# A change to a kernel

A Trainium2 kernel in raw Bass. Each change is traced through the code before it is run; then its result is given, and at the end why.

## The inputs

From the reference program:

~~~python
kernel_name = 'mk_early_fusion_d1_tok_img512_r4_6033d2'
~~~

The reference program's inputs, by name, type and shape:

~~~text
x: float32 [64, 3, 224, 224]
txt: float32 [64, 128, 128]
L0_tok_W: float32 [128, 2352]
L0_tok_b: float32 [128]
L0_tok_class_token: float32 [1, 128]
L0_tok_pos_embed: float32 [65, 128]
L0_attn_W_qkv: float32 [128, 256]
L0_attn_gn_qkv_scale: float32 [256]
L0_attn_gn_qkv_bias: float32 [256]
L0_attn_rel_emb: float32 [32, 511]
L0_attn_gn_out_scale: float32 [128]
L0_attn_gn_out_bias: float32 [128]
L0_ffn_Wg: float32 [128, 8]
L0_ffn_W1: float32 [8, 128, 512]
L0_ffn_b1: float32 [8, 512]
L0_ffn_W2: float32 [8, 512, 128]
L0_ffn_b2: float32 [8, 128]
~~~

## The kernel

This version passes the check below. Parts that the changes do not touch are left out, as marked.

~~~python
from contextlib import ExitStack
import concourse.bass as bass
from concourse import mybir
F32 = mybir.dt.float32
F32R = mybir.dt.float32r
BF16 = mybir.dt.bfloat16
ACT = mybir.ActivationFunctionType
ALU = mybir.AluOpType
AX = mybir.AxisListType.X
P = 128
B, C_IN, IMG = 64, 3, 224
NP_, PATCH = 8, 28
NPATCH = NP_ * NP_
ROWS = C_IN * PATCH
TXT = 128
L = 1 + NPATCH + TXT
PAIRS = B // 2
T2 = 2 * L
H, HD, DK = 8, 16, 8
BH = 2 * H
OCT = 25
LP = 8 * OCT
RW = 2 * L - 1
GRP = 4
NG = (OCT + GRP - 1) // GRP
JC = [(0, 128), (128, L - 128)]
E, FF = 8, 512
NF = E * FF // P
RING = 8
LAG = 4
SUM_LAG = 2
GT = [(0, 97), (97, 97), (194, 96), (290, 96)]
GO = [0, 97, L, L + 96]
GW = 97
LN_EPS, GN_EPS = 1e-5, 1e-4
NB0 = 4
NT0 = B // NB0
QS0 = PATCH // 4
CO = {}
_at = 0
for _n, _w in (("ident", P), ("ones", P), ("cen", P), ("g8", P), ("g4", P), ("head", 2 * P), ("mask_bh", BH), ("mask_r", 8), ("mask_q", 8), ("place", HD + HD + HD)):
    CO[_n] = (_at, _w)
    _at += _w
NCONST = _at
EARLY = "txt mean1 var1 bc1 proj gmean gvar gaff nqk nv".split()
OUTPUT = "w2t ot otr ocopy".split()
SCHEDULE = (
    "c c am0 vt hkeep qs0 qs1 c qs2 c qs3 log0 am1 qs4 log1 log2 txt am2 log3 log4 am3 log5 log6 log7 log8 log9 log10 mean1 log11 var1 log12 tr0 c bc1 inv tr1 rel0 c tr2 rel1 tr3 rel2 tr4 rel3 tr5 rel4 tr6 rel5 rel6 c proj pv0 gmean rec0 pv1 rec1 gvar place0 c place1 c omean c gaff ovar c c c c c nqk c c oaff c c onorm c oh2 c c mean2 c c var2 top c gate c c gate2 nv c c bcast w2t w2t xin w2t a w2t ot a a otr hres ocopy"
).split()
AHEAD = SCHEDULE.count("a")
assert SCHEDULE.count("c") + AHEAD == NF and SCHEDULE.count("w2t") == LAG and AHEAD <= LAG
FILLS = (OCT + 1) // 2
QS = (0, 5, 10, 15, 20, OCT)
AM = (0, 7, 13, 19, OCT)
LOGS = 4
def piece_of(cuts, i):
    o = min(2 * i + 1, OCT - 1)
    return sum(o >= c for c in cuts[1:])
def is_first(t):
    return isinstance(t, int) and t == 0
def resident(nc, ctx):
    sb = lambda n, s: ctx.enter_context(nc.sbuf_tensor(n, s, F32))
    return dict(
        con=sb("con", [P, NCONST]),
        wq_z=sb("wq_z", [P, H * DK]),
        wk_z=sb("wk_z", [P, H * DK]),
        wv_s=sb("wv_s", [P, P]),
        vec=sb("vec", [P, 16]),
        pos_s=sb("pos_s", [P, 1 + NPATCH]),
        wg_s=sb("wg_s", [P, E]),
        b1_s=sb("b1_s", [P, NF]),
        b2_s=sb("b2_s", [P, E]),
        rv=sb("rv", [P, (LP + P) * HD]),
        w2_s=sb("w2_s", [P, NF, P]),
        rw=sb("rw", [P, RW]),
        rv_in=ctx.enter_context(nc.semaphore("rv_in")),
        w2_in=ctx.enter_context(nc.semaphore("w2_in")),
        const_in=ctx.enter_context(nc.semaphore("const_in")))
N_CONST = 16 * (13 + 8)
def patch_embed(nc, a, tok_scratch, R):
    with ExitStack() as ctx:
        sb = lambda n, s, d=F32: ctx.enter_context(nc.sbuf_tensor(n, s, d))
        sem = lambda n: ctx.enter_context(nc.semaphore(n))
# ... lines 84 to 88 left out
        ps = [ctx.enter_context(nc.psum_tensor(f"tok_ps{i}", [P, 512], F32)) for i in range(2)]
# ... lines 90 to 94 left out
        HALF = PATCH // 2
        X_ALL = 16 * C_IN * NB0
        def load(sp, i, slot):
            for b in range(NB0):
                for c in range(C_IN):
                    src = a["x"][bass.ds(i * NB0 + b, 1), c, :, :].rearrange("b (y r) w -> r (b y) w", r=PATCH)
                    dst = xt[c * PATCH:(c + 1) * PATCH, slot, b * NP_ * IMG:(b + 1) * NP_ * IMG]
                    sp.dma_start(dst.rearrange("r (y w) -> r y w", w=IMG), src).then_inc(x_in[slot], 16)
        def steps(slot, s0, s1):
            return xt[:, slot, :].rearrange("p (n s) -> p s n", s=PATCH)[:, s0:s1, :]
        @block.sync
        def _(sp):
            load(sp, 0, 0)
            sp.wait_ge(wt_zeroed, 1)
            sp.dma_start(wt[0:ROWS, :, :], a["w_tok"]).then_inc(w_in, 16)
            load(sp, 1, 1)
            with sp.Fori(0, NT0 // 2 - 1) as k:
                for slot in range(2):
                    sp.wait_ge(act_packed, k * 4 + 2 * slot + 2)
                    sp.wait_ge(dve_packed, k * 4 + 2 * slot + 2)
                    load(sp, k * 2 + 2 + slot, slot)
            sp.dma_start(R["rv"][:, :], a["rel_v"]).then_inc(R["rv_in"], 16)
            sp.dma_start(R["w2_s"][:, :, :], a["w2"]).then_inc(R["w2_in"], 16)
        @block.gpsimd
        def _(pool):
            nc.gpsimd.memset(wt[64:P, :, :], 0.0).then_inc(wt_zeroed, 1)
            nc.gpsimd.memset(xs[64:P, 1, :, :], 0.0).then_inc(zeroed, 1)
        @block.tensor
        def _(pe):
            pe.wait_ge(w_in, 16)
            with pe.Fori(0, NT0 // 2) as k:
                for slot in range(2):
                    pe.wait_ge(tok_copied, k * 2 + slot + 1)
                    for s in range(PATCH):
                        if s % QS0 == 0:
                            half, part = divmod(s // QS0, 2)
                            pe.wait_ge((act_packed, dve_packed)[half], k * 4 + 2 * slot + part + 1)
                        m = nc.tensor.matmul(ps[slot][:, 0:n], wt[:, s, :], xs[:, slot, s, :], start=(s == 0), stop=(s == PATCH - 1))
                    m.then_inc(x_used, 1)
        @block.scalar
        def _(act):
            vec = R["vec"]
            for dst, src in [(R["con"][:, :], a["consts"]), (R["wq_z"][:, :], a["wq"]), (R["wk_z"][:, :], a["wk"]),
# ... lines 138 to 140 left out
                             (R["b2_s"][:, :], a["b2"])]:
                act.dma_start(dst, src).then_inc(R["const_in"], 16)
            for r in range(8):
                c0 = 126 - r
                act.dma_start(R["rw"][r:P - 7 + r:8, :], a["rel_rev"][:, c0:c0 + RW]).then_inc(R["const_in"], 16)
            def pack(k, slot):
                act.wait_ge(x_used, k * 2 + slot + 1)
                act.wait_ge(x_in[slot], k * X_ALL + X_ALL)
                for s in (0, QS0):
                    nc.scalar.activation(xs[0:ROWS, slot, s:s + QS0, :], steps(slot, s, s + QS0), ACT.Copy).then_inc(act_packed, 1)
            def copy_tokens(k, slot):
                act.wait_ge(x_used, k * 2 + slot + 3)
                act.wait_ge(tok_out[slot], k * 16 + 16)
                nc.scalar.activation(tok[:, slot, :], ps[slot][:, 0:n], ACT.Copy).then_inc(tok_copied, 1)
                act.wait_ge(tok_copied, k * 2 + slot + 3)
                act.dma_start(tok_scratch[:, bass.ds(k * (2 * NB0) + slot * NB0, NB0), :],
                              tok[:, slot, :].rearrange("p (b n) -> p b n", b=NB0)).then_inc(tok_out[slot], 16)
# ... lines 158 to 171 left out
            nc.vector.memset(xs[64:P, 0, :, :], 0.0).then_inc(zeroed, 1)
            dve.sem_inc(tok_copied, 2)
            dve.sem_inc(x_used, 2)
            dve.wait_ge(zeroed, 2)
            for slot in range(2):
                dve.sem_inc(tok_out[slot], 16)
            with dve.Fori(0, NT0 // 2) as k:
                for slot in range(2):
                    dve.wait_ge(x_used, k * 2 + slot + 1)
                    dve.wait_ge(x_in[slot], k * X_ALL + X_ALL)
                    for s in (HALF, HALF + QS0):
                        nc.vector.tensor_copy(xs[0:ROWS, slot, s:s + QS0, :], steps(slot, s, s + QS0)).then_inc(dve_packed, 1)
def fused_block(nc, txt, w1, tok_scratch, u_scratch, out, R):
    with ExitStack() as ctx:
        sb = lambda n, s, d=F32: ctx.enter_context(nc.sbuf_tensor(n, s, d))
        sem = lambda n: ctx.enter_context(nc.semaphore(n))
        con, wq_z, wk_z, wv_s, vec, pos_s, wg_s, b1_s, b2_s, rv, w2_s, rw = (
            R[n] for n in "con wq_z wk_z wv_s vec pos_s wg_s b1_s b2_s rv w2_s rw".split())
        K = {n: con[:, a:a + w] for n, (a, w) in CO.items()}
        ident, ones, g8, g4 = K["ident"], K["ones"], K["g8"], K["g4"]
        b2x2 = sb("b2x2", [P, 1])
        half = sb("half", [P, 3])
        w1_hi = sb("w1_hi", [P, NF * P], F32R)
        w1_lo = sb("w1_lo", [P, NF * P], F32R)
        tok = sb("tok2", [P, 2, NPATCH])
        txt_s = sb("txt_s", [P, 2, P])
        h = sb("h", [P, 2, L])
        h2 = sb("h2", [P, T2])
        t1 = sb("t1", [P, 2 * LP])
        t2 = sb("t2", [P, 2 * LP])
        e1 = sb("e1", [P, 2 * LP])
        e2 = sb("e2", [P, 2 * LP])
        q_f, k_f = sb("q_f", [P, LP]), sb("k_f", [P, LP])
        st, st_o = sb("st", [P, 4, 6]), sb("st_o", [P, 2, 6])
# ... lines 206 to 208 left out
        a_rep = sb("a_rep", [P, BH, LP])
        a_bd = sb("a_bd", [P, OCT, BH, 8])
        mx = sb("mx", [P, 32])
        sm = sb("sm", [P, 2, 32])
        inv = sb("inv", [P, OCT, 8])
        lp = sb("lp", [P, OCT, L])
        pr = [sb(f"probs{c}", [P, OCT, BH, 8]) for c in range(2)]
        v_pad = [sb(f"v_pad{b}", [P, 2, H, 32]) for b in range(2)]
        top8 = sb("top8", [P, 4, 8])
        dl = sb("dl", [P, 8])
        wait_slot = sb("wait_slot", [P, 4])
        ep = sb("ep", [P, 8])
        rs1, rs2 = sb("rs1", [P, 4]), sb("rs2", [P, 4])
        x_hi = sb("x_hi", [P, T2], F32R)
        x_lo = sb("x_lo", [P, T2], F32R)
        ratio = sb("ratio", [P, T2])
        hres = sb("hres", [P, T2])
        gelu1 = sb("gelu1", [P, RING, T2])
        gelu2 = sb("gelu2", [P, RING, T2])
        o_s = sb("o_s", [P, 4, P])
        wm = lp[:, :, 0:P].rearrange("p o (b r) -> p o b r", r=8)
        w1_st = [x[:, :, :, :].rearrange("p a b c -> p (a b c)")[:, 0:4 * FF] for x in pr]
        bank = [ctx.enter_context(nc.psum_tensor(f"bank{i}", [P, 512], F32)) for i in range(8)]
        zb, yb, lg, pv, misc = bank[0:2], bank[2], bank[3:5], bank[5:7], bank[7]
        lt = bank[3:7]
        LN = {"1": (misc, e1, e2, rs1), "2": (pv[0], t1, t2, rs2)}
        names = """w1_in w1_hi_ready w1_split setup_dve setup_pool setup_act tok_in txt_t h_ready qk_ready v_ready
            bn mv_ready gmean gspread gvar gve grstd affine_part affine norm q_spread a_spread a_masked u_out log_ready max_done log_done
            vt v_copied tr_ready tr0_copied tr1_copied wm_done pv_done pv_ready inv_part inv_ready rec_done o_part obn omv omean ospread ovar ove orstd oaff_part oaffine
            onorm h2_ready logits top_done dl_ready e_ready e1_ready gap_ready p1_part p1_ready bcast_ready
            xp_done ffn_in xh_done gtmp otmp rel_ready z_ready z2_done g_done hres_done h_kept hs_done w2_done ot_ready o_t os_ready out_done""".split()
        S = {n: sem(n) for n in names}
        for n in ("const_in", "rv_in", "w2_in"):
            S[n] = R[n]
        for k in ("1", "2"):
            for n in ("mean", "delta", "square", "var", "vareps", "rstd", "rstd_bc", "x"):
                S[n + k] = sem(n + k)
        GS, GB, OS, OB, BT, CL = vec[:, 0:4], vec[:, 4:8], vec[:, 8:9], vec[:, 9:10], vec[:, 10:11], vec[:, 11:12]
        V2 = lambda t: t[:, 0:T2]
        block = ctx.enter_context(nc.Block())
        def turn(attend, mlp, end, n, late, early):
            f, ahead, w = AHEAD, 0, NF - LAG
            for s in SCHEDULE:
                if s == "c":
                    if n is not None:
                        mlp(f, n)
                    f += 1
                elif s == "a":
                    if late is not None:
                        mlp(ahead, late)
                    ahead += 1
                elif s in OUTPUT:
                    if n is not None:
                        end(s, n, w)
                    w += s == "w2t"
                elif s in EARLY:
                    if early is not None:
                        attend(s, early)
                elif late is not None:
                    attend(s, late)
        def turns(eng, attend, mlp, end, setup=lambda: None):
            for s in EARLY:
                attend(s, 0)
            setup()
            turn(attend, mlp, end, None, 0, 1)
            with eng.Fori(0, PAIRS - 2) as n:
                turn(attend, mlp, end, n, n + 1, n + 2)
            turn(attend, mlp, end, PAIRS - 2, PAIRS - 1, None)
            turn(attend, mlp, end, PAIRS - 1, None, None)
        def ring_wait(eng, sem_, f, n):
            eng.wait_ge(sem_, n * NF + f + 1)
        @block.sync
        def _(sp):
            def tokens(t, spread_free=lambda: None):
                sp.dma_start(tok[:, :, :], tok_scratch[:, bass.ds(t * 2, 2), :]).then_inc(S["tok_in"], 16)
                spread_free()
                sp.dma_start(txt_s[:, :, :], txt[bass.ds(t * 2, 2), :, :].rearrange("b t c -> t b c")).then_inc(S["tok_in"], 16)
            def spread(t):
                sp.wait_ge(S["norm"], t * 4 + 2)
                for src, x in enumerate((k_f, q_f)):
                    sp.dma_start(u_scratch[src, :, :, :].rearrange("d b i -> b d i"), x[:, :]).then_inc(S["u_out"], 16)
                sp.wait_ge(S["u_out"], t * 32 + 32)
                sp.dma_start(a_rep[:, :, :], u_scratch[:, :, :, :].rearrange("s d b i -> (s d) (b i)").unsqueeze(1)
                             .broadcast_to([2 * DK, 8, BH * LP])).then_inc(S["a_spread"], 16)
            def store(n):
                sp.wait_ge(S["os_ready"], n * 2 + 4)
                for k, (a, w) in enumerate(GT):
                    sp.dma_start(out[bass.ds(n * T2 + a, w), :], o_s[0:w, k, :]).then_inc(S["out_done"], 16)
            tokens(0)
            for piece in range(2):
                sp.dma_start(w1_st[piece].rearrange("d (e f) -> d e f", f=FF),
                             w1[4 * piece:4 * piece + 4, :, :].rearrange("e d f -> d e f")).then_inc(S["w1_in"], 16)
            for t in range(2):
                sp.wait_ge(S["h_ready"], t * 2 + 2)
                tokens(t + 1, lambda: sp.wait_ge(S["log_ready"], t * FILLS) if t else None)
                spread(t)
            with sp.Fori(0, PAIRS - 3) as n:
                sp.wait_ge(S["h_ready"], n * 2 + 6)
                tokens(n + 3, lambda: sp.wait_ge(S["log_ready"], n * FILLS + 2 * FILLS))
                spread(n + 2)
                store(n)
            sp.wait_ge(S["log_ready"], (PAIRS - 1) * FILLS)
            spread(PAIRS - 1)
            store(PAIRS - 3)
            store(PAIRS - 2)
            store(PAIRS - 1)
            sp.wait_ge(S["out_done"], 64 * PAIRS + 64)
        @block.tensor
        def _(pe):
            mm = nc.tensor.matmul
            def w2_step(f, n):
                if f == 0:
                    pe.wait_ge(S["os_ready"], n * 2 + 2)
                    pe.wait_ge(S["w2_in"], 16)
                pe.wait_ge(S["hs_done"], n * NF + f + 1 + RING)
                mm(yb[:, 0:T2], w2_s[:, f, :], gelu1[:, f % RING, :], start=(f == 0), stop=(f == NF - 1)).then_inc(S["w2_done"], 1)
            def mlp(f, n):
                if f == 0:
                    pe.wait_ge(S["xh_done"], n + 1)
                if f >= 2 or not is_first(n):
                    pe.wait_ge(S["g_done"], n * (2 * NF) + 2 * (f - 2) + 1)
                z = zb[f % 2][:, 0:T2]
                w = slice(f * P, (f + 1) * P)
                mm(z, w1_hi[:, w], x_hi[:, :], start=True, stop=False)
                mm(z, w1_lo[:, w], x_hi[:, :], start=False, stop=False)
                if f == 0:
                    pe.wait_ge(S["ffn_in"], n * 2 + 2)
                mm(z, w1_hi[:, w], x_lo[:, :], start=False, stop=True).then_inc(S["z_ready"], 1)
                if f >= LAG:
                    w2_step(f - LAG, n)
            def end(s, n, f):
                if s == "w2t":
                    w2_step(f, n)
                elif s == "otr":
                    pe.wait_ge(S["ot_ready"], n + 1)
                    for k, (a, w) in enumerate(GT):
                        i = nc.tensor.transpose(yb[0:w, k * P:(k + 1) * P], hres[:, a:a + w], ident)
                    i.then_inc(S["o_t"], 1)
            def mean_of(k, t):
                pe.wait_ge(S["h_ready" if k == "1" else "h2_ready"], t * 2 + 2)
                src = h[:, :, :].rearrange("p b l -> p (b l)") if k == "1" else h2[:, :]
                mm(LN[k][0][:, 0:T2], ones if k == "1" else K["cen"], src, start=True, stop=True).then_inc(S["mean" + k], 1)
            def var_of(k, t):
                ps, _, sq, _ = LN[k]
                pe.wait_ge(S["square" + k], t + 1)
                for i, a in enumerate(GO):
                    m = mm(ps[0:GW, i:i + 1], sq[:, a:a + GW], ones[:, 0:1], start=True, stop=True)
                m.then_inc(S["var" + k], 1)
                if k == "2":
                    for i, a in enumerate(GO):
                        m = mm(pv[1][0:GW, 8 * i:8 * i + 8], t1[:, a:a + GW], wg_s[:, :], start=True, stop=True)
                    m.then_inc(S["logits"], 1)
            def broadcast(ps, cols):
                for i, a in enumerate(GO):
                    m = mm(ps[:, a:a + GW], cols[0:GW, i:i + 1].broadcast_to([GW, P]), ident[0:GW, 0:GW],
                           start=True, stop=True)
                return m
            def transpose_v(t):
                pe.wait_ge(S["norm"], t * 4 + 4)
                for b in range(2):
                    for c, (j0, jn) in enumerate(JC):
                        i = nc.tensor.transpose(misc[0:jn, (2 * b + c) * P:(2 * b + c + 1) * P],
                                                e2[:, b * L + j0:b * L + j0 + jn], ident)
                i.then_inc(S["vt"], 1)
            def attend(s, t):
                if s == "txt":
                    pe.wait_ge(S["tok_in"], t * 32 + 32)
                    if not is_first(t):
                        pe.wait_ge(S["v_copied"], t * 4)
                    for b in range(2):
                        i = nc.tensor.transpose(misc[:, b * P:(b + 1) * P], txt_s[:, b, :], ident)
                    i.then_inc(S["txt_t"], 1)
                elif s in ("mean1", "mean2"):
# ... lines 382 to 384 left out
                elif s == "bc1":
                    pe.wait_ge(S["rstd1"], t + 1)
                    broadcast(misc, rs1).then_inc(S["rstd_bc1"], 1)
                elif s == "proj":
                    pe.wait_ge(S["x1"], t + 1)
# ... lines 390 to 393 left out
                    i.then_inc(S["qk_ready"], 1)
                    mm(lg[0][:, 0:T2], wv_s[:, :], V2(e2), start=True, stop=True).then_inc(S["v_ready"], 1)
                elif s == "gmean":
                    pe.wait_ge(S["mv_ready"], t * 4 + 4)
                    mm(lg[1][:, 0:4], g8, mv[:, :, 0], start=True, stop=True).then_inc(S["gmean"], 1)
                elif s == "gvar":
                    pe.wait_ge(S["gspread"], t + 1)
                    mm(lg[1][:, 0:4], g8, gst[:, 3, :], start=True, stop=True).then_inc(S["gvar"], 1)
                elif s == "vt":
                    transpose_v(t)
# ... lines 404 to 444 left out
                elif s[:3] == "rel":
# ... lines 446 to 452 left out
                    elif g >= 2:
                        pe.wait_ge(S["wm_done"], t * NG + g - 1)
                    octs = range(g * GRP, min(OCT, (g + 1) * GRP))
                    for o in octs:
                        part = pv[g % 2][:, (o - octs[0]) * P:(o - octs[0] + 1) * P]
                        mm(part, rv[:, (8 * o + P) * HD:(8 * o + P) * HD + P], pr[0][:, o, :, :], start=True, stop=False)
                        m = mm(part, rv[0:JC[1][1], 8 * o * HD:8 * o * HD + P], pr[1][0:JC[1][1], o, :, :],
                               start=False, stop=True)
                    m.then_inc(S["rel_ready"], 1)
                elif s in ("place0", "place1"):
                    b = int(s[5])
                    pe.wait_ge(S["rec_done"], t * 2 + b + 1)
                    for e in range(2):
                        for j in range(H // 2):
                            hh = 2 * j + e
                            m = mm(pv[b][32 * j:32 * j + 32, 0:LP], K["place"][:, 16 - 16 * e:48 - 16 * e],
                                   wm[:, :, H * b + hh, :], start=False, stop=(e == 1), skip_group_check=True,
                                   tile_position=(0, 32 * j))
                    m.then_inc(S["pv_ready"], 1)
                elif s == "omean":
                    pe.wait_ge(S["omv"], t * 2 + 2)
                    mm(pv[0][:, 0:2], g4, mv_o[:, :, 0], start=True, stop=True).then_inc(S["omean"], 1)
                elif s == "ovar":
                    pe.wait_ge(S["ospread"], t + 1)
                    mm(pv[0][:, 0:2], g4, gst_o[:, 3, 0:2], start=True, stop=True).then_inc(S["ovar"], 1)
                elif s == "bcast":
                    pe.wait_ge(S["p1_ready"], t + 1)
                    broadcast(pv[1], ep[:, 4:8])
                    broadcast(pv[0], ep[:, 0:4]).then_inc(S["bcast_ready"], 1)
            pe.wait_ge(S["const_in"], N_CONST)
            pe.wait_ge(S["setup_dve"], 7)
            turns(pe, attend, mlp, end, lambda: pe.wait_ge(S["w1_split"], 2))
        @block.vector
        def _(dve):
            v = nc.vector
            def carry_wait(k):
                v.memset(wait_slot[:, k:k + 1], 0.0)
            def mlp(f, n):
                dve.wait_ge(S["z_ready"], n * NF + f + 1)
                ring_wait(dve, S["hs_done"], f, n)
                v.tensor_tensor(gelu2[:, f % RING, :], zb[f % 2][:, 0:T2], ratio[:, :], ALU.mult).then_inc(S["z2_done"], 1)
            def end(s, n, _f):
                if s == "ot":
                    dve.wait_ge(S["w2_done"], n * NF + NF + RING)
                    dve.wait_ge(S["hres_done"], n + 1)
                    v.tensor_tensor(hres[:, :], yb[:, 0:T2], hres[:, :], ALU.add).then_inc(S["ot_ready"], 1)
                elif s == "ocopy":
                    dve.wait_ge(S["o_t"], n + 1)
                    dve.wait_ge(S["out_done"], n * 64 + 64)
                    v.tensor_copy(o_s[0:GW, 0:2, :], yb[0:GW, 0:2 * P].rearrange("p (k c) -> p k c", k=2)).then_inc(S["os_ready"], 1)
                    v.tensor_copy(o_s[0:96, 2:4, :], yb[0:96, 2 * P:4 * P].rearrange("p (k c) -> p k c", k=2)).then_inc(S["os_ready"], 1)
            def layernorm(s, k, t):
                src = h[:, :, :].rearrange("p b l -> p (b l)") if k == "1" else h2[:, :]
                ps, delta, sq, rs = LN[k]
                if s == "mean":
                    dve.wait_ge(S["mean" + k], t + 1)
                    if k == "1":
                        v.tensor_tensor(V2(delta), src, ps[:, 0:T2], ALU.subtract).then_inc(S["delta" + k], 1)
                    else:
                        v.tensor_copy(V2(delta), ps[:, 0:T2]).then_inc(S["delta" + k], 1)
                    dve.wait_ge(S["delta" + k], t + 1)
                    v.tensor_tensor(V2(sq), V2(delta), V2(delta), ALU.mult).then_inc(S["square" + k], 1)
                elif s == "var":
                    dve.wait_ge(S["var" + k], t + 1)
                    v.tensor_scalar(rs[0:GW, 0:4], ps[0:GW, 0:4], LN_EPS, None, ALU.add).then_inc(S["vareps" + k], 1)
                else:
                    dve.wait_ge(S["rstd_bc" + k], t + 1)
                    v.tensor_tensor(V2(sq), V2(delta), ps[:, 0:T2], ALU.mult).then_inc(S["x" + k], 1)
            def group_spread(m, stats, gs, psum, ready, tmp, done, t):
                gm, dm, d2, spread = (gs[:, i, 0:m] for i in range(4))
                dve.wait_ge(ready, t + 1)
                v.tensor_copy(gm, psum)
                v.tensor_tensor(dm, stats[:, 0:m, 0], psum, ALU.subtract).then_inc(tmp, 1)
                dve.wait_ge(tmp, t * 2 + 1)
                v.tensor_tensor(d2, dm, dm, ALU.mult).then_inc(tmp, 1)
                dve.wait_ge(tmp, t * 2 + 2)
                v.tensor_tensor(spread, d2, stats[:, 0:m, 1], ALU.add).then_inc(done, 1)
            def group_affine(m, gs, rstd, part, done, scale, bias, t):
                gm, _, d2, _, rs, sc, bi = (gs[:, i, 0:m] for i in range(7))
                dve.wait_ge(rstd, t + 1)
                v.tensor_tensor(sc, scale, rs, ALU.mult).then_inc(part, 1)
                dve.wait_ge(part, t * 2 + 1)
                v.tensor_tensor(d2, gm, sc, ALU.mult).then_inc(part, 1)
                dve.wait_ge(part, t * 2 + 2)
                v.tensor_tensor(bi, bias, d2, ALU.subtract).then_inc(done, 1)
            def inverse_out(b, t):
                dve.wait_ge(S["pv_done"], t * 2 + b + 1)
                v.tensor_copy(t2[:, b * LP:b * LP + L], pv[b][:, 256:256 + L]).then_inc(S["rec_done"], 1)
            def attend(s, t):
                if s == "txt":
# ... lines 543 to 545 left out
                    v.scalar_tensor_tensor(out=h[:, :, 1:1 + NPATCH], in0=tok[:, :, :], scalar=BT,
                                           in1=pos_s[:, 1:].unsqueeze(1).broadcast_to([P, 2, NPATCH]),
                                           op0=ALU.add, op1=ALU.mult).then_inc(S["h_ready"], 1)
                    dve.wait_ge(S["txt_t"], t + 1)
                    v.tensor_copy(h[:, :, 1 + NPATCH:], misc[:, 0:2 * P].rearrange("p (b l) -> p b l", b=2)).then_inc(S["h_ready"], 1)
# ... lines 551 to 574 left out
                elif s[:2] == "am":
# ... lines 576 to 578 left out
                    v.tensor_tensor(a_bd[:, o0:o1, :, :],
                                    a_rep[:, :, 8 * o0:8 * o1].rearrange("p b (o r) -> p o b r", r=8),
                                    K["mask_q"].unsqueeze(1).unsqueeze(1).broadcast_to([P, o1 - o0, BH, 8]),
                                    ALU.mult).then_inc(S["a_masked"], 1)
                elif s[:3] == "log":
                    i = int(s[3:])
# ... lines 585 to 594 left out
                elif s == "inv":
# ... lines 596 to 598 left out
                    v.tensor_tensor(inv[:, :, :], sm[:, 1, 0:OCT].unsqueeze(2).broadcast_to([P, OCT, 8]),
                                    K["mask_q"].unsqueeze(1).broadcast_to([P, OCT, 8]), ALU.mult).then_inc(S["inv_ready"], 1)
                elif s in ("rec0", "rec1"):
                    inverse_out(int(s[3]), t)
                elif s[:3] == "rel":
# ... lines 604 to 606 left out
                    v.tensor_tensor(wm[:, g * GRP:g * GRP + w, :, :],
                                    pv[g % 2][:, 0:w * P].rearrange("p (o b r) -> p o b r", o=w, r=8),
                                    K["mask_r"].unsqueeze(1).unsqueeze(1).broadcast_to([P, w, BH, 8]),
                                    ALU.mult).then_inc(S["wm_done"], 1)
                elif s in ("place0", "place1"):
                    b = int(s[5])
                    bs = slice(b * LP, b * LP + L)
                    dve.wait_ge(S["pv_ready"], t * 2 + b + 1)
                    dve.wait_ge(S["rec_done"], t * 2 + b + 1)
                    v.tensor_tensor(t1[:, bs], pv[b][:, 0:L], t2[:, bs], ALU.mult).then_inc(S["o_part"], 1)
                    dve.wait_ge(S["o_part"], t * 2 + b + 1)
                    v.bn_stats(st_o[:, b, :], t1[:, bs]).then_inc(S["obn"], 1)
                    dve.wait_ge(S["obn"], t * 2 + b + 1)
                    carry_wait(1 + b)
# ... lines 621 to 623 left out
                elif s == "ovar":
                    dve.wait_ge(S["ovar"], t + 1)
                    v.tensor_scalar(gst_o[:, 4, 0:2], pv[0][:, 0:2], GN_EPS, None, ALU.add).then_inc(S["ove"], 1)
                elif s == "oaff":
                    group_affine(2, gst_o, S["orstd"], S["oaff_part"], S["oaffine"],
                                 OS.broadcast_to([P, 2]), OB.broadcast_to([P, 2]), t)
                elif s == "oh2":
                    for b in range(2):
                        dve.wait_ge(S["onorm"], t * 2 + b + 1)
                        bs = slice(b * L, (b + 1) * L)
                        v.tensor_tensor(h2[:, bs], h2[:, bs], t2[:, b * LP:b * LP + L], ALU.add).then_inc(S["h2_ready"], 1)
                elif s == "top":
                    dve.wait_ge(S["logits"], t + 1)
                    carry_wait(3)
                    for k in range(4):
                        v.max(top8[0:GW, k, :], pv[1][0:GW, 8 * k:8 * k + 8]).then_inc(S["top_done"], 1)
                    dve.wait_ge(S["top_done"], t * 4 + 4)
                    v.tensor_tensor(dl[0:GW, 0:4], top8[0:GW, :, 1], top8[0:GW, :, 0], ALU.subtract).then_inc(S["gap_ready"], 1)
                elif s == "gate":
                    dve.wait_ge(S["gap_ready"], t + 1)
                    dve.wait_ge(S["rstd2"], t + 1)
                    v.tensor_tensor(dl[0:GW, 0:4], dl[0:GW, 0:4], rs2[0:GW, 0:4], ALU.mult).then_inc(S["dl_ready"], 1)
                elif s == "gate2":
                    dve.wait_ge(S["e_ready"], t + 1)
                    v.tensor_tensor(dl[0:GW, 4:8], ep[0:GW, 0:4], half[0:GW, 2:3].broadcast_to([GW, 4]), ALU.add).then_inc(S["e1_ready"], 1)
                    dve.wait_ge(S["e1_ready"], t + 1)
                    v.reciprocal(ep[0:GW, 4:8], dl[0:GW, 4:8]).then_inc(S["p1_part"], 1)
                    dve.wait_ge(S["p1_part"], t + 1)
                    v.tensor_tensor(ep[0:GW, 4:8], ep[0:GW, 4:8], rs2[0:GW, 0:4], ALU.mult).then_inc(S["p1_ready"], 1)
                elif s == "bcast":
                    dve.wait_ge(S["bcast_ready"], t + 1)
                    v.tensor_tensor(V2(t2), V2(t1), pv[1][:, 0:T2], ALU.mult).then_inc(S["xp_done"], 1)
                elif s == "xin":
                    if not is_first(t):
                        dve.wait_ge(S["z2_done"], t * NF)
                    v.tensor_copy(ratio[:, :], pv[0][:, 0:T2]).then_inc(S["ffn_in"], 1)
                    dve.wait_ge(S["xh_done"], t + 1)
                    v.tensor_tensor(x_lo[:, :], V2(t2), x_hi[:, :].bitcast(F32), ALU.subtract).then_inc(S["ffn_in"], 1)
                elif s == "hres":
                    if not is_first(t):
                        dve.wait_ge(S["o_t"], t)
                    v.tensor_tensor(hres[:, :], h2[:, :], b2x2[:, :].broadcast_to([P, T2]), ALU.add).then_inc(S["hres_done"], 1)
            z = S["setup_dve"]
            v.memset(q_f[:, :], 0.0); v.memset(k_f[:, :], 0.0).then_inc(z, 2)
            v.memset(half[:, 0:1], -0.5).then_inc(z, 1)
            v.memset(half[:, 2:3], 1.0)
            v.memset(half[:, 1:2], 2.718281828459045).then_inc(z, 1)
            v.memset(v_pad[0][:, :, :, :], 0.0); v.memset(v_pad[1][:, :, :, :], 0.0).then_inc(z, 1)
            dve.wait_ge(S["const_in"], N_CONST)
            for b in range(2):
                v.tensor_tensor(h[:, b, 0:1], CL, pos_s[:, 0:1], ALU.mult)
            v.tensor_reduce(b2x2[:, :], b2_s[:, :], AX, ALU.add).then_inc(z, 1)
            dve.wait_ge(z, 6)
            v.tensor_scalar(b2x2[:, :], b2x2[:, :], 2.0, None, ALU.mult).then_inc(z, 1)
            dve.sem_inc(S["out_done"], 64)
            dve.sem_inc(S["os_ready"], 2)
            dve.sem_inc(S["hs_done"], RING)
            dve.sem_inc(S["w2_done"], RING)
            def split_w1():
                for piece in range(2):
                    dve.wait_ge(S["w1_hi_ready"], piece + 1)
                    a = slice(2048 * piece, 2048 * piece + 2048)
                    v.tensor_tensor(w1_lo[:, a], w1_st[piece], w1_hi[:, a].bitcast(F32), ALU.subtract).then_inc(S["w1_split"], 1)
            turns(dve, attend, mlp, end, split_w1)
        @block.scalar
        def _(act):
            a = nc.scalar.activation
            def mlp(f, n):
                act.wait_ge(S["z2_done"], n * NF + f + 1)
                ring_wait(act, S["w2_done"], f, n)
                a(gelu1[:, f % RING, :], zb[f % 2][:, 0:T2], ACT.Gelu, bias=b1_s[:, f:f + 1]).then_inc(S["g_done"], 1)
                a(gelu2[:, f % RING, :], gelu2[:, f % RING, :], ACT.Gelu, bias=b1_s[:, f:f + 1]).then_inc(S["g_done"], 1)
            def copy_v(t):
                act.wait_ge(S["vt"], t + 1)
                if not is_first(t):
                    act.wait_ge(S["pv_done"], t * 2)
                for b in range(2):
                    for c, (j0, jn) in enumerate(JC):
                        blk = v_pad[b][0:jn, c, :, :].rearrange("p h n -> p (h n)")
                        dst = bass.AP(tensor=blk.tensor, offset=blk.offset, ap=[list(blk.ap[0]), [64, H // 2], [32 + HD, 2], [1, HD]])
                        a(dst, misc[0:jn, (2 * b + c) * P:(2 * b + c + 1) * P].rearrange("p (j e d) -> p j e d", j=H // 2, e=2),
                          ACT.Copy).then_inc(S["v_copied"], 1)
            def attend(s, t):
# ... lines 707 to 739 left out
                elif s == "onorm":
                    act.wait_ge(S["oaffine"], t + 1)
                    for b in range(2):
                        bs = slice(b * LP, b * LP + L)
                        a(t2[:, bs], t1[:, bs], ACT.Identity, bias=gst_o[:, 6, b:b + 1], scale=gst_o[:, 5, b:b + 1]).then_inc(S["onorm"], 1)
                elif s == "xin":
                    act.wait_ge(S["xp_done"], t + 1)
                    a(x_hi[:, :], V2(t2), ACT.Copy).then_inc(S["xh_done"], 1)
            act.wait_ge(S["setup_dve"], 5)
            act.wait_ge(S["const_in"], N_CONST)
# ... lines 750 to 754 left out
        def _(pool):
            g = nc.gpsimd
            def gelu_sum(f, n):
                pool.wait_ge(S["g_done"], n * (2 * NF) + 2 * f + 2)
                g.tensor_tensor(gelu1[:, f % RING, :], gelu1[:, f % RING, :], gelu2[:, f % RING, :], ALU.add).then_inc(S["hs_done"], 1)
            def mlp(f, n):
                if f >= SUM_LAG:
                    gelu_sum(f - SUM_LAG, n)
            def end(s, n, f):
                if s == "w2t" and f >= NF - SUM_LAG:
                    gelu_sum(f, n)
            def rsqrt(x, ready, done, t):
                pool.wait_ge(ready, t + 1)
                g.tensor_tensor(x, x, half[0:x.shape[0], 0:1].broadcast_to(list(x.shape)), ALU.pow).then_inc(done, 1)
            def attend(s, t):
                if s in ("var1", "var2"):
                    rsqrt(LN[s[3]][3][0:GW, 0:4], S["vareps" + s[3]], S["rstd" + s[3]], t)
                elif s == "gvar":
                    rsqrt(gst[:, 4, :], S["gve"], S["grstd"], t)
                elif s == "ovar":
                    rsqrt(gst_o[:, 4, 0:2], S["ove"], S["orstd"], t)
                elif s[:2] == "qs":
                    o0, o1 = QS[int(s[2]):int(s[2]) + 2]
                    if s == "qs0":
                        pool.wait_ge(S["norm"], t * 4 + 2)
                        if not is_first(t):
                            pool.wait_ge(S["log_ready"], t * FILLS)
                    g.tensor_tensor(q_bd[:, o0:o1, :, :],
                                    q_f[:, 8 * o0:8 * o1].rearrange("p (o r) -> p o r", r=8).unsqueeze(2).broadcast_to([P, o1 - o0, BH, 8]),
                                    K["mask_bh"].unsqueeze(1).unsqueeze(3).broadcast_to([P, o1 - o0, BH, 8]), ALU.mult).then_inc(S["q_spread"], 1)
                elif s == "gate":
                    pool.wait_ge(S["dl_ready"], t + 1)
                    g.tensor_tensor(ep[0:GW, 0:4], half[0:GW, 1:2].broadcast_to([GW, 4]), dl[0:GW, 0:4], ALU.pow).then_inc(S["e_ready"], 1)
            pool.wait_ge(S["setup_dve"], 5)
            pool.wait_ge(S["const_in"], N_CONST)
            turns(pool, attend, mlp, end)
def build(nc, a, out):
    tok_scratch = nc.dram_tensor("tok_scratch", (P, B, NPATCH), F32, kind="Internal").ap()
    u_scratch = nc.dram_tensor("u_scratch", (2, DK, BH, LP), F32, kind="Internal").ap()
    with ExitStack() as ctx:
        R = resident(nc, ctx)
        patch_embed(nc, a, tok_scratch, R)
        fused_block(nc, a["txt"], a["w1"], tok_scratch, u_scratch, out.rearrange("b l c -> (b l) c"), R)
def shape_constants(np):
    c = np.zeros((P, NCONST), np.float32)
    p = np.arange(P)
    def put(name, value):
        a, w = CO[name]
        c[:, a:a + w] = value
    put("ident", np.eye(P))
    put("ones", 1.0 / P)
    put("head", (p[:, None, None] // 8 == 8 * np.arange(2)[None, :, None] + p[None, None] // HD).reshape(P, -1))
    put("cen", np.eye(P) - 1.0 / P)
    put("g8", (p[:, None] // 8 == p[None] // 8) / 8.0)
    put("g4", (p[:, None] // 4 == p[None] // 4) / 4.0)
    put("mask_bh", p[:, None] // DK == np.arange(BH)[None])
    put("mask_r", p[:, None] // HD == np.arange(8)[None])
    put("mask_q", p[:, None] % 8 == np.arange(8)[None])
    w = np.zeros((P, 3 * HD))
    w[:, HD:2 * HD] = p[:, None] % HD == np.arange(HD)[None]
    put("place", w)
    return c
def kernel(**inputs):
# ... lines 818 to 823 left out
    def gn_columns(v):
        q, k, val = (v.reshape(H, 2 * HD)[:, s].reshape(-1) for s in parts)
        return [np.concatenate([q, q]), np.concatenate([k, k]), val, val]
# ... lines 827 to 842 left out
    aps = {k[3:]: nc.dram_tensor(k, v.shape, mybir.dt.from_np(v.dtype), kind="ExternalInput").ap() for k, v in arrays.items()}
    out = nc.dram_tensor("out", (B, L, P), F32, kind="ExternalOutput").ap()
# ... lines 845 to 847 left out
~~~

## The check

Each version is built for the chip and then run in the instruction-level simulator with its race detector on. The run must end, and the outputs must be finite and agree with the reference within bounds. A version can fail by a data race, a semaphore race, a deadlock, NaN or inf, wrong values, a read of memory that it has not written, or a refusal by the build. The simulator fills memory that was never written with NaN and refuses most reads of bytes that still belong to an earlier tile. The race detector takes semaphore waits and drains, with what follows from them, as order. Queue order serves between TensorE's matmuls and transposes, except in the row-tile case below; on another engine it does not order a compute instruction's write after an earlier compute instruction's read, whatever the distance. It also counts as data races, when nothing orders them, two engines on one PSUM bank and 32-partition quadrant, reads included; two matmuls from different row tiles of one tiling mode into one bank and quadrant; and two Pool instructions in which different Q7 cores both read or both write the same 16 partitions, the cores being counted from each operand's start partition. A wait on an engine's compute instruction covers its earlier compute instructions. Most reads of SBUF or PSUM bytes last written under another tensor's name are refused, padding included.

## Change 1, to the kernel above

~~~diff
--- before.py
+++ after.py
@@ -30,8 +30,8 @@
 LAG = 4
 SUM_LAG = 2
 GT = [(0, 97), (97, 97), (194, 96), (290, 96)]
-GO = [0, 97, L, L + 96]
 GW = 97
+GO = [0, GW, 2 * GW, 3 * GW]
 LN_EPS, GN_EPS = 1e-5, 1e-4
 NB0 = 4
 NT0 = B // NB0
@@ -181,7 +181,7 @@
                     dve.wait_ge(x_in[slot], k * X_ALL + X_ALL)
                     for s in (HALF, HALF + QS0):
                         nc.vector.tensor_copy(xs[0:ROWS, slot, s:s + QS0, :], steps(slot, s, s + QS0)).then_inc(dve_packed, 1)
-def fused_block(nc, txt, w1, tok_scratch, u_scratch, out, R):
+def fused_block(nc, txt, w1, tok_scratch, u_scratch, g_scratch, out, R):
     with ExitStack() as ctx:
         sb = lambda n, s, d=F32: ctx.enter_context(nc.sbuf_tensor(n, s, d))
         sem = lambda n: ctx.enter_context(nc.semaphore(n))
@@ -218,6 +218,7 @@
         dl = sb("dl", [P, 8])
         wait_slot = sb("wait_slot", [P, 4])
         ep = sb("ep", [P, 8])
+        g_bc = sb("g_bc", [P, 2, T2])
         rs1, rs2 = sb("rs1", [P, 4]), sb("rs2", [P, 4])
         x_hi = sb("x_hi", [P, T2], F32R)
         x_lo = sb("x_lo", [P, T2], F32R)
@@ -235,7 +236,7 @@
         names = """w1_in w1_hi_ready w1_split setup_dve setup_pool setup_act tok_in txt_t h_ready qk_ready v_ready
             bn mv_ready gmean gspread gvar gve grstd affine_part affine norm q_spread a_spread a_masked u_out log_ready max_done log_done
             vt v_copied tr_ready tr0_copied tr1_copied wm_done pv_done pv_ready inv_part inv_ready rec_done o_part obn omv omean ospread ovar ove orstd oaff_part oaffine
-            onorm h2_ready logits top_done dl_ready e_ready e1_ready gap_ready p1_part p1_ready bcast_ready
+            onorm h2_ready logits top_done dl_ready e_ready e1_ready gap_ready p1_part p1_ready r_out e_out p1_out p1_bc e_bc
             xp_done ffn_in xh_done gtmp otmp rel_ready z_ready z2_done g_done hres_done h_kept hs_done w2_done ot_ready o_t os_ready out_done""".split()
         S = {n: sem(n) for n in names}
         for n in ("const_in", "rv_in", "w2_in"):
@@ -283,6 +284,22 @@
                 sp.dma_start(tok[:, :, :], tok_scratch[:, bass.ds(t * 2, 2), :]).then_inc(S["tok_in"], 16)
                 spread_free()
                 sp.dma_start(txt_s[:, :, :], txt[bass.ds(t * 2, 2), :, :].rearrange("b t c -> t b c")).then_inc(S["tok_in"], 16)
+            def columns_out(row, cols, c0, done):
+                for k in range(4):
+                    sp.dma_start(row[k * GW:k * GW + GW].unsqueeze(1), cols[0:GW, c0 + k:c0 + k + 1]).then_inc(done, 16)
+            def repeat(dst, row, done):
+                sp.dma_start(dst, row[0:T2].unsqueeze(0).broadcast_to([P, T2])).then_inc(done, 16)
+            def repeat_gates(t):
+                sp.wait_ge(S["e_ready"], t + 1)
+                columns_out(g_scratch[0, :], ep, 0, S["e_out"])
+                sp.wait_ge(S["p1_ready"], t + 1)
+                columns_out(g_scratch[1, :], ep, 4, S["p1_out"])
+                if not is_first(t):
+                    sp.wait_ge(S["ffn_in"], t * 2)
+                sp.wait_ge(S["p1_out"], t * 64 + 64)
+                repeat(g_bc[:, 1, :], g_scratch[1, :], S["p1_bc"])
+                sp.wait_ge(S["e_out"], t * 64 + 64)
+                repeat(g_bc[:, 0, :], g_scratch[0, :], S["e_bc"])
             def spread(t):
                 sp.wait_ge(S["norm"], t * 4 + 2)
                 for src, x in enumerate((k_f, q_f)):
@@ -302,14 +319,18 @@
                 sp.wait_ge(S["h_ready"], t * 2 + 2)
                 tokens(t + 1, lambda: sp.wait_ge(S["log_ready"], t * FILLS) if t else None)
                 spread(t)
+            repeat_gates(0)
             with sp.Fori(0, PAIRS - 3) as n:
                 sp.wait_ge(S["h_ready"], n * 2 + 6)
                 tokens(n + 3, lambda: sp.wait_ge(S["log_ready"], n * FILLS + 2 * FILLS))
                 spread(n + 2)
+                repeat_gates(n + 1)
                 store(n)
             sp.wait_ge(S["log_ready"], (PAIRS - 1) * FILLS)
             spread(PAIRS - 1)
+            repeat_gates(PAIRS - 2)
             store(PAIRS - 3)
+            repeat_gates(PAIRS - 1)
             store(PAIRS - 2)
             store(PAIRS - 1)
             sp.wait_ge(S["out_done"], 64 * PAIRS + 64)
@@ -360,7 +381,8 @@
                     m.then_inc(S["logits"], 1)
             def broadcast(ps, cols):
                 for i, a in enumerate(GO):
-                    m = mm(ps[:, a:a + GW], cols[0:GW, i:i + 1].broadcast_to([GW, P]), ident[0:GW, 0:GW],
+                    w = min(GW, T2 - a)
+                    m = mm(ps[:, a:a + w], cols[0:GW, i:i + 1].broadcast_to([GW, P]), ident[0:GW, 0:w],
                            start=True, stop=True)
                 return m
             def transpose_v(t):
@@ -475,10 +497,6 @@
                 elif s == "ovar":
                     pe.wait_ge(S["ospread"], t + 1)
                     mm(pv[0][:, 0:2], g4, gst_o[:, 3, 0:2], start=True, stop=True).then_inc(S["ovar"], 1)
-                elif s == "bcast":
-                    pe.wait_ge(S["p1_ready"], t + 1)
-                    broadcast(pv[1], ep[:, 4:8])
-                    broadcast(pv[0], ep[:, 0:4]).then_inc(S["bcast_ready"], 1)
             pe.wait_ge(S["const_in"], N_CONST)
             pe.wait_ge(S["setup_dve"], 7)
             turns(pe, attend, mlp, end, lambda: pe.wait_ge(S["w1_split"], 2))
@@ -651,12 +669,13 @@
                     dve.wait_ge(S["p1_part"], t + 1)
                     v.tensor_tensor(ep[0:GW, 4:8], ep[0:GW, 4:8], rs2[0:GW, 0:4], ALU.mult).then_inc(S["p1_ready"], 1)
                 elif s == "bcast":
-                    dve.wait_ge(S["bcast_ready"], t + 1)
-                    v.tensor_tensor(V2(t2), V2(t1), pv[1][:, 0:T2], ALU.mult).then_inc(S["xp_done"], 1)
+                    dve.wait_ge(S["p1_bc"], t * 16 + 16)
+                    v.tensor_tensor(V2(t2), V2(t1), g_bc[:, 1, :], ALU.mult).then_inc(S["xp_done"], 1)
                 elif s == "xin":
                     if not is_first(t):
                         dve.wait_ge(S["z2_done"], t * NF)
-                    v.tensor_copy(ratio[:, :], pv[0][:, 0:T2]).then_inc(S["ffn_in"], 1)
+                    dve.wait_ge(S["e_bc"], t * 16 + 16)
+                    v.tensor_tensor(ratio[:, :], g_bc[:, 0, :], half[:, 2:3].broadcast_to([P, T2]), ALU.mult).then_inc(S["ffn_in"], 1)
                     dve.wait_ge(S["xh_done"], t + 1)
                     v.tensor_tensor(x_lo[:, :], V2(t2), x_hi[:, :].bitcast(F32), ALU.subtract).then_inc(S["ffn_in"], 1)
                 elif s == "hres":
@@ -667,6 +686,8 @@
             v.memset(q_f[:, :], 0.0); v.memset(k_f[:, :], 0.0).then_inc(z, 2)
             v.memset(half[:, 0:1], -0.5).then_inc(z, 1)
             v.memset(half[:, 2:3], 1.0)
+            for x in (e1, e2, t1, t2):
+                v.memset(x[:, T2:], 0.0)
             v.memset(half[:, 1:2], 2.718281828459045).then_inc(z, 1)
             v.memset(v_pad[0][:, :, :, :], 0.0); v.memset(v_pad[1][:, :, :, :], 0.0).then_inc(z, 1)
             dve.wait_ge(S["const_in"], N_CONST)
@@ -791,10 +812,11 @@
 def build(nc, a, out):
     tok_scratch = nc.dram_tensor("tok_scratch", (P, B, NPATCH), F32, kind="Internal").ap()
     u_scratch = nc.dram_tensor("u_scratch", (2, DK, BH, LP), F32, kind="Internal").ap()
+    g_scratch = nc.dram_tensor("g_scratch", (3, 4 * GW), F32, kind="Internal").ap()
     with ExitStack() as ctx:
         R = resident(nc, ctx)
         patch_embed(nc, a, tok_scratch, R)
-        fused_block(nc, a["txt"], a["w1"], tok_scratch, u_scratch, out.rearrange("b l c -> (b l) c"), R)
+        fused_block(nc, a["txt"], a["w1"], tok_scratch, u_scratch, g_scratch, out.rearrange("b l c -> (b l) c"), R)
 def shape_constants(np):
     c = np.zeros((P, NCONST), np.float32)
     p = np.arange(P)
~~~

### Trace

1. The diff, in order.
- `GO` goes from [0, 97, 193, 289] to [0, 97, 194, 291].
- `fused_block` takes `g_scratch`.
- New SBUF tensor `g_bc` [P, 2, T2].
- `bcast_ready` leaves the names; `r_out e_out p1_out p1_bc e_bc` join them.
- The sync engine gains `columns_out`, `repeat` and `repeat_gates`, with calls before, in and after its loop.
- `broadcast` trims its last width.
- TensorE's `bcast` branch, which wrote `pv[1]` and `pv[0]`, goes.
- VectorE's `bcast` and `xin` read `g_bc`, waiting on `p1_bc` and `e_bc`.
- Four memsets cover `e1, e2, t1, t2` from column T2.
- `build` makes DRAM `g_scratch` (3, 388).

2. Token groups. L = 193, T2 = 386, LP = 200, so `t1` has 400 columns. The last group starts at 291, and `sq[:, a:a + GW]` reads columns 291 to 387, two past T2. Who wrote 386 and 387? `v.memset(x[:, T2:], 0.0)` does, under the same names. The next line's increment on `half[:, 1:2]` covers it, TensorE waits `setup_dve` 7, and VectorE itself waits `z` 6 before its later writes. The counts stay 2, 1, 1, 1, 1, 1 = 7.

3. Can the two extra tokens become NaN? In LN1 `sq` is `e2`; on the printed lines those columns hold zero, so the variance is 0 + 1e-5 and the power is finite. In LN2 `t2` columns 200 to 392 hold the `onorm` result for batch 1, and `t1` holds the attention output there. Both are finite, so rows 95 and 96 of column 3 carry harmless numbers. `broadcast` computes w = min(97, 386 - 291) = 95 and uses `ident[0:GW, 0:w]`, so these rows meet only zeros and the write ends at 386. `repeat` reads `row[0:T2]`, which drops elements 386 and 387. Values agree.

4. Are the extra reads ordered with later writes? Columns 386 and 387 of `t2` are next written by `rec1` of the following pair, in the same instruction that writes columns 291 to 385, which TensorE already read. VectorE has waited `var2` and `logits` by then. No new pair of accesses is left open.

5. Removed block. TensorE no longer waits `p1_ready`. That wait also placed VectorE's reads of `pv[1]` in `top` before later TensorE writes to the bank. What remains is `mlp(0, n)`: TensorE waits `xh_done` n+1, ScalarE raises it after `xp_done`, and VectorE raises that in `bcast`, after `top`. The 'a' entry or the next turn's first 'c' comes before `log0` and `rel0`. Banks 5 and 6 stay protected. The `rel` waits are partly left out; this link does not need them.

6. Gate columns. `columns_out` sends four [97, 1] columns, each adding 16: pair 0 ends at 64, pair 1 at 128, pair 31 at 2048. The waits are `t * 64 + 64`, the full sum. `e_ready` comes after the pool's write of `ep[0:GW, 0:4]`, and `p1_ready` after the final multiply.

7. Reuse. Could the pool rewrite `ep[:, 0:4]` for pair t+1 under the DMA? It needs `dl_ready`, which VectorE raises after `xin` of pair t waited `e_bc`, which the sync engine issued only after `e_out` was complete. `ep[:, 4:8]` is covered through `p1_bc`. `g_scratch` rows are rewritten only after the same chain. `g_bc` is refilled after `ffn_in` reaches 2t, by which VectorE has finished both of its reads for pair t-1. All ordered.

8. Sync queue progress. Pair 0: `spread(1)` needs `nqk` of pair 1, which lies before `gate` in that turn; then `repeat_gates(0)`. In the loop, n = 0 handles gates 1 and n = 28 gates 29. The tail does 30 and 31. `store(0)` needs `ocopy` of pair 0, after `gate` of pair 1 in the same turn; `ocopy` of pair 0 needs only the seeded 64. At the end, gates 30 belong to turn 29, then store 29, gates 31, store 30, store 31. No cycle appears.

9. Operands. `ratio` is `g_bc[:, 0, :]` times `half[:, 2:3]`, which is 1.0, both from partition 0. The DMAs touch only SBUF and DRAM. `r_out` is allocated and never used. The semaphore count is near 100, under the 256 on the core, of which some are reserved.

10. Space, since `g_bc` costs 2 × 386 × 4 = 3088 bytes per partition. Resident tensors: `con` 976 × 4 = 3904; the small ones from `wq_z` to `b2_s` 1540; `rv` 20992; `w2_s` 16384; `rw` 1540. Sum 44360.

11. Block tensors:
- `b2x2` and `half` 16, `w1_hi` and `w1_lo` 32768, `tok2` 512, `txt_s` 1024, `h` and `h2` 3088.
- `t1, t2, e1, e2` 6400, `q_f` and `k_f` 1600, `st` and `st_o` 144. Running total 89912.
- `a_rep` and `a_bd` 25600, `mx`, `sm`, `inv` 1184, `lp` 19300, `pr` 25600, `v_pad` 4096. Running total 165692.
- `top8, dl, wait_slot, ep` 208, `rs1, rs2` 32, `x_hi, x_lo, ratio, hres` 6176, `gelu1, gelu2` 24704, `o_s` 2048. Running total 198860.
- `q_bd` is declared in the left-out lines, but its use as [P, OCT, BH, 8] fixes at least 12800. Total 211660.

12. Step 11 itemises 400 bytes less in its first group than a re-addition gives: 44360 + 16 + 32768 + 512 + 1024 + 3088 + 6400 + 1600 + 144 = 89912, so the figure stands. `mv`, `gst` and their partners add a few hundred bytes, near 212000. The Trainium skill's SBUF page gives 224 KiB less a 16 KiB descriptor scratch, about 208 KiB. The old kernel fits with under 1.4 KB spare. With `g_bc` the printed part alone is 211660 + 3088 = 214748, which is about 1,900 bytes over.

13. Could the limit be higher? The construction of `nc` is left out, so a smaller scratch cannot be excluded. The old total lying just below 208 KiB, with `wm` laid over `lp` and `w1_st` over `pr`, points to that limit being in force.

14. Weighing. Ordering, values and progress close on printed lines. The allocation of `g_bc` is met at build time, before anything runs, and exceeds the stated budget. The forecast is a refusal for lack of SBUF; if the scratch is smaller than stated, the version should pass.

Verdict before the run: the build refuses it (chance of passing: 27 in 100).

### Result

The version produced NaN or inf.

~~~text
NonfiniteError: rs2 has 1 nan elements, 0.25773195876288657%
~~~

## Trying a fix

The message counts 1 NaN in `rs2`, 0.2577% of 388 values, which is `rs2[0:GW, 0:4]` with 97 rows and 4 columns. With `GO` now ending at 3 * GW = 291, the last group covers columns 291 to 387, though `V2(sq)` squares only 0 to 385. In LN2 `sq` is `t2`, and columns 386 and 387 still hold the signed `onorm` result of batch 1. `var_of` averages them with `ones` over the partitions. A negative average below -1e-5 survives the added `LN_EPS`, and `rsqrt` raises it to -0.5, giving NaN. Step 3 of the trace asked only for finite data. The new `GO` line sets this off. A repair can put non-negative data there for every pair, after `oh2` has read it; a setup memset is overwritten. Widening the LN2 square does that and keeps the four equal groups.

~~~diff
--- before.py
+++ after.py
@@ -530,5 +530,6 @@
                         v.tensor_copy(V2(delta), ps[:, 0:T2]).then_inc(S["delta" + k], 1)
                     dve.wait_ge(S["delta" + k], t + 1)
-                    v.tensor_tensor(V2(sq), V2(delta), V2(delta), ALU.mult).then_inc(S["square" + k], 1)
+                    w = T2 if k == "1" else 4 * GW
+                    v.tensor_tensor(sq[:, 0:w], delta[:, 0:w], delta[:, 0:w], ALU.mult).then_inc(S["square" + k], 1)
                 elif s == "var":
                     dve.wait_ge(S["var" + k], t + 1)
~~~

Columns 386 and 387 of `t2` become squares of the finite attention output in `t1`, so every LN2 average is non-negative. `oh2` has read those columns before `mean2` lets VectorE on, and ScalarE's `onorm` write was waited for, so the wider write is ordered. LN1 keeps its zeros. No space or semaphore is added. The remaining risk is a race hidden behind the NaN in the new gate DMAs or the removed `p1_ready` wait, whose printed orders appear closed. Chance of passing: 86 in 100.

The patched version passed the check.

The run confirms that the wider LN2 square removes the NaN, that the build has room for `g_bc`, and that no hidden race shows in the simulator; the patched version was not run on a chip. The patch cures the fault: rows 95 and 96 of column 3 now average squares. It adds no wait and widens each LN2 square by two columns. LN1 needs no mending on the printed lines, where its two columns stay zero.

## Why change 1 failed

The rule that decides the case is arithmetic in the code: `ALU.pow` with -0.5 needs a positive base. A mean of squares plus `LN_EPS` is sure to be one; a mean of signed values plus `LN_EPS` is not. In the kernel before the change, the last group started at `L + 96` = 289 and ended at column 385, so it read squares alone.

On the printed lines a chip's output would not suffer: both rows reach only elements 386 and 387 of `g_scratch`, and `repeat` reads `row[0:T2]`.

The trace in hindsight. Step 3 went wrong. It found the right bytes, `onorm` values in `t2`, but closed with "Both are finite, so rows 95 and 96 of column 3 carry harmless numbers." It checked finiteness and not sign. Its remark that the rows meet only zeros in `ident` does not apply to `rs2`, whose values no longer reach `broadcast` through `ep`; and zero times NaN would not have been a shield.

Steps 10 to 14 forecast a refusal for space. Recounted, the sums hold: 211660, and 214748 with `g_bc`, if `q_bd` is its own fp32 tensor of 12800 bytes. Step 12's opening claim of 400 bytes less is false: its own re-addition gives the same 89912. The version was built and ran, and the patched version keeps the same allocations and passes, so the forecast of a refusal was wrong. Step 13 treated the nearness of the old total as evidence of the limit. Either the build's limit is above the 208 KiB of step 12, or the left-out lines take less than step 11 assumed; the printed lines do not tell which.

Step 14's "Ordering, values and progress close on printed lines" repeats step 3's error for the values, and its statement that the version should pass with a smaller scratch falls with it.

To carry over. When a change widens a read into columns whose leftover values feed an operation with a limited domain, such as a power of -0.5, check that those values keep its input inside that domain, not only that they are written and finite.
